# Lambda-layer bottleneck block with group normalization and a residual sum

A Trainium2 kernel in raw Bass, and a series of changes to it. Each change is traced through the code, then its result is given.

For each image the kernel normalizes `X` by groups, projects it to queries, keys and values, applies position and content lambdas over windows of `V`, and adds a final product to the residual. TensorE writes every product of the main part into three rotating `ring` tensors or, for the lambda sums, into two `acc` tensors; ScalarE and VectorE read them. `Uses` gives each named product a slot and a fill count, and `take` makes TensorE wait for the reader of the product three places earlier in the same order. The loop over images runs `lam` of one image, `front` of the next and `output` of the first, with the next image's `LEAD` products placed among the last output tiles. GpSimd splits the queries, adds its share of the output tiles and fills the content rows of `V`; semaphores counted per image order all engines and the loads and stores.

## The inputs

The reference program's inputs, by name, type and shape:

~~~text
x: float32 [32, 512, 64, 64]
L0_conv_conv1_w: float32 [128, 512]
L0_conv_bn1_g: float32 [128]
L0_conv_bn1_b: float32 [128]
L0_conv_bn1_m: float32 [128]
L0_conv_bn1_v: float32 [128]
L0_conv_q_w: float32 [64, 128]
L0_conv_bnq_g: float32 [64]
L0_conv_bnq_b: float32 [64]
L0_conv_bnq_m: float32 [64]
L0_conv_bnq_v: float32 [64]
L0_conv_k_w: float32 [16, 128]
L0_conv_v_w: float32 [32, 128]
L0_conv_bnv_g: float32 [32]
L0_conv_bnv_b: float32 [32]
L0_conv_bnv_m: float32 [32]
L0_conv_bnv_v: float32 [32]
L0_conv_emb: float32 [16, 15, 15]
L0_conv_bn2_g: float32 [128]
L0_conv_bn2_b: float32 [128]
L0_conv_bn2_m: float32 [128]
L0_conv_bn2_v: float32 [128]
L0_conv_conv3_w: float32 [512, 128]
L0_conv_bn3_g: float32 [512]
L0_conv_bn3_b: float32 [512]
L0_conv_bn3_m: float32 [512]
L0_conv_bn3_v: float32 [512]
~~~

## The kernel

This version passes the check below. Parts that the changes do not touch are left out, as marked.

~~~python
from contextlib import ExitStack
import concourse.bass as bass
from concourse import mybir
F32 = mybir.dt.float32
BF16 = mybir.dt.bfloat16
ALU = mybir.AluOpType
ACT = mybir.ActivationFunctionType
AX_X = mybir.AxisListType.X
P = 128
EPS = 1e-5
GROUPS = 32
R = 15
PAD = (R - 1) // 2
BY, BX = 8, 8
PIX = BY * BX
WY, WX = BY + R - 1, BX + R - 1
WIN = WY * WX
NT = 4
LASTW = WIN - (NT - 1) * P
NPART = 3
SPLIT = [(0, 0), (1, 0), (2, 0), (0, 1), (1, 1), (0, 2)]
CHUNK = 1024
STAT_STEPS = [4, 5, 6, 7, 9, 10, 11, 12]
GN_AFTER = {13: "gmean", 14: "gvar", 15: "bias1"}
ROWS = 2
PARTS = BY // ROWS
POOL_TILES = [1, 2, 4, 6, 8, 10, 12, 13]
EXP_AFTER = 3
SUM_AFTER = 1
VECTOR_PART = 1
WGEN_AT = [0, 3, 6, 9]
def front_order():
    return ["c0", "c1", "q0", "k0", "c2", "q1", "k1", "c3", "q2", "k2", "q3", "k3"]
def lambda_order(with_stats):
    order = []
    for i in range(16):
        if i < 15:
            order += [f"w{i + 1}.{part}" for part in range(PARTS)]
        if with_stats and i in GN_AFTER:
            order.append(GN_AFTER[i])
    return order
LEAD = [f"w0.{part}" for part in range(PARTS)] + ["cl"]
LEAD_AT = {12: 1, 13: 1, 14: 1, 15: 2}
def output_order(with_lead):
    order, lead = [], list(LEAD)
    for n in range(16):
        order.append(f"o{n // 4}.{n % 4}")
        for _ in range(LEAD_AT.get(n, 0) if with_lead else 0):
            order.append(lead.pop(0))
    return order
def lambda_block(nc, x, w1, bn1, wq, bnq, wk, wv, bnv, emb, bn2, w3, bn3, out):
    B, C, H, W = x.shape
    N = H * W
    CT = C // P
    MID = w1.shape[0]
    QC = wq.shape[0]
    DK = wk.shape[0]
    DV = wv.shape[0]
    HEADS = QC // DK
    KV = DV + DK
    NCH = N // CHUNK
    HALF = 512
    NBY, NXB = H // BY, W // BX
    XQ = 2
    NQ = NXB // XQ
    NBLK = NBY * XQ
    UNITS = NQ * NT
    assert MID == P and HEADS * DV == P and DV == 32 and NCH == 4 and CT == 4 and NQ == 4
    XM = (H + 2 * PAD + BY - 1) // BY
    WPAD = W + 2 * PAD
    PT = N // P
    CPG = C // GROUPS
    KC = LASTW + DK
    ECOLS = WX + BX
    EOFF = BX * WY
# ... lines 76 to 78 left out
    with ctx:
        def sb(name, shape, dt=F32):
            return ctx.enter_context(nc.sbuf_tensor(name, shape, dt))
        def sem(name):
            return ctx.enter_context(nc.semaphore(name))
        X = sb("X", [P, NCH, CT, CHUNK])
        region = sb("region", [P, 2 * NBLK * HEADS * PIX])
        Q = sb("Q", [len(SPLIT) * DK, HEADS, N], BF16)
        h2 = sb("h2", [P, N])
        V = sb("V", [P, NT, NXB, NBY * DV])
        vX = sb("vX", [W, BY, XM, DV])
        vD = nc.dram_tensor("v_windows", (WPAD, WY, NBY * DV), F32, kind="Internal").ap()
        vS = sb("vS", [P, PT, DV])
        kS = sb("kS", [P, PT, DK])
        T = sb("T", [P, CHUNK])
# ... lines 94 to 100 left out
        qD = nc.dram_tensor("q_parts", (QC, NPART, N), BF16, kind="Internal").ap()
        Epad = sb("Epad", [len(SPLIT) * DK, ECOLS * WY], BF16)
        Elast = sb("Elast", [len(SPLIT) * DK, PIX, P], BF16)
        vbias = sb("vbias", [P, DV])
        st = sb("st", [P, CT, 2 * NCH, 6])
        mv = sb("mv", [P, CT, 2])
# ... lines 107 to 111 left out
        gtmp = sb("gtmp", [P, CT])
        gve = sb("gve", [P, CT])
        gvar = sb("gvar", [P, CT])
        gsq = sb("gsq", [P, CT])
        rstd = sb("rstd", [P, CT])
        bnew = sb("bnew", [P, CT])
        rcur = sb("rcur", [P, CT])
        r1cur = sb("r1cur", [P, CT])
        bcur = sb("bcur", [P, CT])
        nb1 = sb("nb1", [P, 1])
        kst = sb("kst", [P, PT])
        clS = sb("clS", [DK, DV])
        zeros = sb("zeros", [DK, DV])
        Wt = region[:, :].rearrange("p (u b n) -> p u b n", u=2, n=HEADS * PIX)
        h1 = region[:, 0:2 * CHUNK].rearrange("p (u n) -> p u n", u=2)
        q0 = region[0:QC, 2 * CHUNK:2 * CHUNK + N // 2].bitcast(BF16)
        q12 = region[QC:2 * QC, 2 * CHUNK:2 * CHUNK + N].bitcast(BF16).rearrange("p (a n) -> p a n", a=2)
        r1 = region[QC:2 * QC, 2 * CHUNK + N:4 * CHUNK + N].rearrange("p (u n) -> p u n", u=2)
        Qv = Q[:, :, :].rearrange("p h (yb yo xb xo) -> p h xb yb yo xo", yo=BY, xb=NXB, xo=BX)
        h2v = h2[:, :].rearrange("p (y x) -> p y x", x=W)
        Vv = V[:, :, :, :].rearrange("p t xb (yb v) -> p t xb yb v", v=DV)
        o = 0
        w1r = region[:, o:o + C]; o += C
        w3r = region[:, o:o + CT * P].rearrange("p (t n) -> p t n", t=CT); o += CT * P
        wqr = region[0:QC, o:o + MID]; o += MID
        wkvr = region[0:KV, o:o + MID]; o += MID
        vbb = region[0:DV, o:o + P]; o += P
        NE = len(SPLIT) * DK
        RR = R * R
# ... lines 141 to 143 left out
        o += NPART * 128
        dlt = region[0:NE, o:o + DK]; o += DK
        Esel = region[0:NE, o:o + 128].bitcast(BF16)[:, 0:RR]; o += 128
        ring = [ctx.enter_context(nc.psum_tensor(f"ring{i}", [P, CHUNK], F32)) for i in range(3)]
        acc = [ctx.enter_context(nc.psum_tensor(f"acc{i}", [P, HALF], F32)) for i in range(2)]
# ... lines 149 to 195 left out
        HEAD = 1
        N_VOUT = -(-WY // BY)
        VEC_TILES = [n for n in range(NCH * CT) if n not in POOL_TILES]
        W_ACT = (PARTS - 1) * UNITS + 1
        NPOOL, NVEC = len(POOL_TILES), len(VEC_TILES)
        GN_USES = ["gmean", "gvar", "bias1"]
        FRONT = front_order()
        LAM = lambda_order(True)
        LAM_END = lambda_order(False)
        OUT = output_order(True)
        OUT_END = output_order(False)
        FIRST = len(GN_USES + FRONT + LEAD)
        PER = len(LAM) + len(FRONT) + len(OUT)
        assert PER % 3 == 0
        class Uses:
            def __init__(self, order, start, it):
                self.order, self.it = order, it
                self.at = {name: n for n, (name, _b) in enumerate(order)}
                self.start = start
            def slot(self, name):
                return (self.start + self.at[name]) % 3
            def full(self, name):
                return self.it * (PER // 3) + (self.start + self.at[name]) // 3 + 1
            def before(self, name):
                n = self.at[name] - 3
                return self.order[n] if n >= 0 else None
# ... lines 222 to 242 left out
        def images(order, b):
            return [(name, b) for name in order]
        def uses_before_loop():
            return Uses(images(GN_USES + FRONT + LEAD, 0), 0, 0)
        def uses_in_loop(b):
            order = [(name, b + 1 if name in GN_USES else b) for name in LAM] + images(FRONT, b + 1)
            return Uses(order + [(name, b + 1 if name in LEAD else b) for name in OUT], FIRST, b)
        def uses_after_loop():
            return Uses(images(LAM_END + OUT_END, B - 1), FIRST, B - 1)
        block = ctx.enter_context(nc.Block())
        @block.sync
        def _(sp):
            def load_x(b, j):
                sp.dma_start(X[:, j, :, :], xv[b, :, :, j * CHUNK:(j + 1) * CHUNK]).then_inc(x_in[j], 16)
            def store_q(b, j):
                sp.wait_ge(qparts_ready, b * NCH + j + 1)
                cols = slice(j * CHUNK, (j + 1) * CHUNK)
                sp.dma_start(qD[:, 0, cols], q0[:, cols]).then_inc(q_out, 16)
                sp.dma_start(qD[:, 1:NPART, cols], q12[:, :, cols]).then_inc(q_out, 16)
            def spread(b):
                sp.wait_ge(vx_ready, b * BY + BY)
                for a in range(0, WY, BY):
# ... lines 265 to 269 left out
                for g, (a, _e) in enumerate(SPLIT):
                    sp.dma_start(Q[g * DK:(g + 1) * DK, :, :],
                                 qD[:, a, :].rearrange("(h k) n -> k h n", k=DK)).then_inc(q_in, 16)
                sp.wait_ge(v_out, b * (16 * N_VOUT) + 16 * N_VOUT)
                row = NBY * DV
# ... lines 275 to 279 left out
            def during_lambda(b, last):
                if not last:
                    for j in range(NCH):
                        sp.wait_ge(out_done[j], b * (16 * CT) + HEAD)
                        load_x(b + 1, j)
            def during_output(b):
                for j in range(NCH):
                    for t in range(CT):
                        n = j * CT + t
                        if n in POOL_TILES:
                            sp.wait_ge(pool_out, b * NPOOL + HEAD + POOL_TILES.index(n) + 1)
                        else:
                            sp.wait_ge(out_ready, b * NVEC + VEC_TILES.index(n) + 1)
                        sp.dma_start(ov[b, :, t, j * CHUNK:(j + 1) * CHUNK],
                                     X[:, j, t, :]).then_inc(out_done[j], 16)
            def reload(b, j):
                sp.dma_start(X[:, j, :, :], xv[b, :, :, j * CHUNK:(j + 1) * CHUNK]).then_inc(res_in[j], 16)
# ... lines 297 to 301 left out
            sp.dma_start(wqr, wq).then_inc(setup_in, 16)
            sp.dma_start(wkvr[0:DV, :], wv).then_inc(setup_in, 16)
            sp.dma_start(wkvr[DV:KV, :], wk).then_inc(setup_in, 16)
            for g in range(len(SPLIT)):
                sp.dma_start(emb6[g * DK:(g + 1) * DK, :], emb.rearrange("k a b -> k (a b)")).then_inc(setup_in, 16)
            sp.wait_ge(setup_pool, 1)
            for n, (bn, size) in enumerate([(bn1, MID), (bn2, P), (bnq, QC), (bnv, DV)]):
# ... lines 309 to 316 left out
            for g, (_a, e) in enumerate(SPLIT):
                sp.dma_start(Esel[g * DK:(g + 1) * DK, :], epart[e][g * DK:(g + 1) * DK, :]).then_inc(setup_edma, 16)
            sp.wait_ge(setup_zero, 1)
            for x0 in (0, PAD + W):
                for a in range(0, WY, BY):
                    n = min(BY, WY - a)
                    sp.dma_start(vD[x0:x0 + PAD, a:a + n, :],
                                 vX[0:PAD, 0:n, 0:NBY, :].rearrange("x r m v -> x r (m v)")).then_inc(setup_vd, 16)
            sp.wait_ge(setup_vd, 2 * N_VOUT * 16)
            for j in range(NCH):
# ... lines 327 to 342 left out
            for j in range(NCH):
                sp.wait_ge(out_done[j], e * (16 * CT) + HEAD)
                reload(e, j)
            during_output(e)
            for j in range(NCH):
                sp.wait_ge(out_done[j], B * 16 * CT + HEAD)
        N_SETUP_IN = 16 * (5 + len(SPLIT) + 16 + 4 * CT)
        @block.tensor
        def _(pe):
            def take(u, name):
                s = u.slot(name)
                prior = u.before(name)
                if prior:
                    pe.wait_ge(*moved(*prior))
                return ring[s], ring_full[s]
            def gn_product(u, b, name):
                if name == "gmean":
                    pe.wait_ge(stats_ready, b * 2 + 1)
                    dst, full = take(u, name)
                    nc.tensor.matmul(dst[:, 0:CT], grp[:, :], mv[:, :, 0], start=True, stop=True).then_inc(full, 1)
                elif name == "gvar":
                    pe.wait_ge(stats_ready, b * 2 + 2)
                    dst, full = take(u, name)
                    nc.tensor.matmul(dst[:, 0:CT], grp[:, :], gve[:, :], start=True, stop=True).then_inc(full, 1)
                else:
                    pe.wait_ge(w1e_ready, b + 1)
                    dst, full = take(u, name)
                    for c in range(CT):
# ... lines 371 to 373 left out
            def front(u, b):
                for name in FRONT:
                    kind, j = name[0], int(name[1])
                    if kind == "c":
                        if j == 0:
                            for i in range(NCH):
                                pe.wait_ge(x_in[i], b * 16 + 16)
                        dst, full = take(u, name)
                        for hh in range(CHUNK // HALF):
                            for c in range(CT):
                                last = nc.tensor.matmul(dst[:, hh * HALF:(hh + 1) * HALF], w1e[:, c, :],
                                                        X[:, j, c, hh * HALF:(hh + 1) * HALF],
                                                        start=(c == 0), stop=(c == CT - 1))
                        last.then_inc(full, 1)
                    elif kind == "q":
                        pe.wait_ge(h1_ready, b * NCH + j + 1)
                        dst, full = take(u, name)
                        for hh in range(CHUNK // HALF):
                            last = nc.tensor.matmul(dst[0:QC, hh * HALF:(hh + 1) * HALF], wqT[:, :],
                                                    h1[:, j % 2, hh * HALF:(hh + 1) * HALF], start=True, stop=True)
                        last.then_inc(full, 1)
                    else:
                        dst, full = take(u, name)
                        for i in range(CHUNK // P):
                            last = nc.tensor.matmul(dst[:, i * KV:(i + 1) * KV], h1[:, j % 2, i * P:(i + 1) * P],
                                                    wkvT[:, :], start=True, stop=True)
                        last.then_inc(full, 1)
            def weights(u, i, part):
                q, t = divmod(i, NT)
                dst, full = take(u, f"w{i}.{part}")
                n = HEADS * NBLK
                for k in range(ROWS * BX):
                    yo, xo = part * ROWS + k // BX, k % BX
                    if t < NT - 1:
                        e0 = EOFF + t * P - xo * WY - yo
                        lhsT = Epad[:, e0:e0 + P]
                    else:
                        lhsT = Elast[:, yo * BX + xo, :]
                    last = nc.tensor.matmul(dst[:, k * n:(k + 1) * n], lhsT,
                                            Qv[:, :, XQ * q:XQ * (q + 1), :, yo, xo],
                                            start=(k * n % HALF == 0), stop=True, skip_group_check=True)
                last.then_inc(full, 1)
            def lead(u, b, name):
                if name == "cl":
                    pe.wait_ge(soft_ready, b * NCH + NCH)
                    dst, full = take(u, name)
                    for i in range(PT):
                        last = nc.tensor.matmul(dst[0:DK, 0:DV], kS[:, i, :], vS[:, i, :],
                                                start=(i == 0), stop=(i == PT - 1))
                    last.then_inc(full, 1)
                else:
                    if name == LEAD[0]:
                        pe.wait_ge(q_in, b * (16 * len(SPLIT)) + 16 * len(SPLIT))
                    weights(u, 0, LEAD.index(name))
            def lam(u, b, with_stats):
                pe.wait_ge(whole_sum, b * NVEC + HEAD)
                pe.wait_ge(cl_ready, b + 1)
                pe.wait_ge(v_in, b * (16 * NT) + 16 * NT)
                for i in range(UNITS):
                    q, t = divmod(i, NT)
                    k = P if t < NT - 1 else KC
                    pe.wait_ge(w_by_act, b * W_ACT + (PARTS - 1) * (i + 1) + 1)
                    if i:
                        pe.wait_ge(w_by_dve, b * (UNITS - 1) + i)
                    if i == NT - 1:
                        pe.wait_ge(content_ready, b + 1)
                    for blk in range(NBLK):
                        if i < UNITS - 1 and blk in WGEN_AT:
                            weights(u, i + 1, WGEN_AT.index(blk))
                        xbi, yb = divmod(blk, NBY)
                        if t == 0 and yb == 0:
                            pe.wait_ge(h2_ready, b * NXB + HEAD + max(XQ * (q - 1) + xbi + 1, 0))
                        for h in range(HEADS):
                            last = nc.tensor.matmul(acc[xbi][h * DV:(h + 1) * DV, yb * PIX:(yb + 1) * PIX],
                                                    Vv[0:k, t, XQ * q + xbi, yb, :],
                                                    Wt[0:k, (i + 1) % 2, blk, h * PIX:(h + 1) * PIX],
                                                    start=(t == 0 and yb == 0), stop=(t == NT - 1),
                                                    skip_group_check=True)
                        if yb == NBY - 1:
                            last.then_inc(half_done, 1)
                    if with_stats and i in GN_AFTER:
                        gn_product(u, b + 1, GN_AFTER[i])
            def output(u, b, order):
                pe.wait_ge(h2_ready, b * NXB + HEAD + NXB)
                for name in order:
                    if name in LEAD:
                        lead(u, b + 1, name)
                        continue
                    j, t = (int(a) for a in name[1:].split("."))
                    dst, full = take(u, name)
                    for hh in range(CHUNK // HALF):
                        n0 = j * CHUNK + hh * HALF
                        last = nc.tensor.matmul(dst[:, hh * HALF:(hh + 1) * HALF], w3T[:, t, :],
                                                h2[:, n0:n0 + HALF], start=True, stop=True)
                    last.then_inc(full, 1)
            pe.wait_ge(setup_scaled, 1)
            pe.wait_ge(setup_pool, 3)
            for c in range(CT):
                nc.tensor.matmul(ring[0][:, c * P:(c + 1) * P], w1r[:, c * P:(c + 1) * P], ident[:, :],
# ... lines 473 to 477 left out
            nc.tensor.matmul(ring[1][:, QC:QC + KV], wkvr, ident[0:KV, 0:KV], start=True, stop=True)
            nc.tensor.matmul(ring[1][:, P:P + DV], vbb, ident[0:DV, 0:DV], start=True, stop=True).then_inc(setup_pe, 1)
            u = uses_before_loop()
            for name in GN_USES:
# ... lines 482 to 493 left out
        def move_weights(engine_copy, u, i, part):
            m = P if i % NT < NT - 1 else KC
            n = ROWS * BX
            src = ring[u.slot(f"w{i}.{part}")][0:m, :].rearrange("m (k h b) -> m h b k", k=n, h=HEADS)
            dst = Wt[0:m, (i + 1) % 2, :, :].rearrange("m b (h y k) -> m h b y k", h=HEADS, k=n)[:, :, :, part, :]
            return engine_copy(dst, src)
        @block.scalar
        def _(act):
            def full(u, name):
                act.wait_ge(ring_full[u.slot(name)], u.full(name))
                return ring[u.slot(name)]
            def sqrt_of_var(b):
                act.wait_ge(gvar_ready, b + 1)
                nc.scalar.activation(gsq[:, :], gvar[:, :], ACT.Sqrt).then_inc(sqrt_done, 1)
            def front(u, b):
                for name in FRONT:
                    kind, j = name[0], int(name[1])
                    if kind == "c":
                        if j == 0:
                            act.wait_ge(nb1_ready, b + 1)
                        if j >= 2:
                            act.wait_ge(ring_full[u.slot(f"k{j - 2}")], u.full(f"k{j - 2}"))
                        src = full(u, name)
                        nc.scalar.activation(h1[:, j % 2, :], src[:, :], ACT.Relu, bias=nb1[:, 0:1])\
                            .then_inc(h1_ready, 1)
                    elif kind == "q":
                        src = full(u, name)
                        nc.scalar.activation(q0[:, j * CHUNK:(j + 1) * CHUNK], src[0:QC, :], ACT.Identity,
                                             bias=pbi[0:QC, 2:3]).then_inc(qh_ready, 1)
                    else:
                        act.wait_ge(r1_ready, b * NCH + j + 1)
                        nc.scalar.copy(q12[:, 0, j * CHUNK:(j + 1) * CHUNK], r1[:, j % 2, :]).then_inc(qm_done, 1)
                        if j:
                            softmax_exp(b, j - 1)
                act.wait_ge(vs_ready, b * NCH + NCH)
                for r in range(BY):
                    m0 = 0 if r >= PAD else 1
                    y0 = m0 * BY + r - PAD
                    odd = y0 % 2
                    nc.scalar.copy(vX[:, r, m0:m0 + NBY, :],
                                   vS[W * odd:W * (odd + 1), y0 // 2:PT:BY // 2, :]).then_inc(vx_ready, 1)
                    if r == EXP_AFTER:
                        softmax_exp(b, NCH - 1)
            def softmax_exp(b, j):
                cols = slice(j * (CHUNK // P), (j + 1) * (CHUNK // P))
                act.wait_ge(kmax_done, b * NCH + j + 1)
                nc.scalar.activation(kS[:, cols, :], kS[:, cols, :], ACT.Exp).then_inc(kexp_done, 1)
            def lead(u, name):
                src = full(u, name)
                if name == "cl":
                    nc.scalar.copy(clS[:, :], src[0:DK, 0:DV]).then_inc(cl_ready, 1)
                else:
                    move_weights(nc.scalar.copy, u, 0, LEAD.index(name)).then_inc(w_by_act, 1)
            def lam(u, b, with_stats):
                act.wait_ge(pool_out, b * NPOOL + HEAD)
                def move(i):
                    for part in range(PARTS):
                        if part != VECTOR_PART:
                            full(u, f"w{i}.{part}")
                            move_weights(nc.scalar.copy, u, i, part).then_inc(w_by_act, 1)
                for i in range(UNITS):
                    if i < UNITS - 1:
                        move(i + 1)
                    q, t = divmod(i, NT)
                    if t == NT - 1:
                        for xbi in range(XQ):
                            act.wait_ge(half_done, b * (XQ * UNITS) + XQ * i + xbi + 1)
                            x0 = (q * XQ + xbi) * BX
                            nc.scalar.activation(h2v[:, :, x0:x0 + BX],
                                                 acc[xbi][:, :].rearrange("p (y x) -> p y x", x=BX), ACT.Relu,
                                                 bias=pbi[:, 1:2], scale=psc[:, 1:2]).then_inc(h2_ready, 1)
                    if with_stats and GN_AFTER.get(i) == "gvar":
                        sqrt_of_var(b + 1)
            def output(u, b, order):
                for name in order:
                    if name in LEAD:
                        lead(u, name)
                        continue
                    j, t = (int(a) for a in name[1:].split("."))
                    if j * CT + t in POOL_TILES:
                        i = POOL_TILES.index(j * CT + t)
                        act.wait_ge(half_sum, b * NPOOL + HEAD + i + 1)
                        nc.scalar.activation(h1[:, i % 2, :], h1[:, i % 2, :], ACT.Relu,
                                             bias=bcur[:, t:t + 1]).then_inc(half_relu, 1)
# ... lines 578 to 595 left out
        def _(dve):
            class Chain:
                def __init__(self, base):
                    self.base, self.n = base, 0
                def __call__(self, ins):
                    self.n += 1
                    ins.then_inc(dve_link, 1)
                    dve.wait_ge(dve_link, self.base + self.n)
            def full(u, name):
                dve.wait_ge(ring_full[u.slot(name)], u.full(name))
                return ring[u.slot(name)]
            def stats_part(b, n):
                j, hh = divmod(n, 2)
                if hh == 0:
                    dve.wait_ge(x_in[j], b * 16 + 16)
                for c in range(CT):
                    last = nc.vector.bn_stats(st[:, c, n, :], X[:, j, c, hh * HALF:(hh + 1) * HALF])
                return last
            def newton(chain, v, r, t):
                chain(nc.vector.tensor_tensor(t, r, r, ALU.mult))
                chain(nc.vector.tensor_tensor(t, t, v, ALU.mult))
                chain(nc.vector.tensor_scalar(t, t, -0.5, 1.5, ALU.mult, ALU.add))
                chain(nc.vector.tensor_tensor(r, r, t, ALU.mult))
            def gn_aggregate(chain, b, last):
                chain(last)
                nc.vector.memset(gtmp[:, :], 0.0)
                for c in range(CT):
                    done = nc.vector.bn_aggr(mv[:, c, :], st[:, c, :, :].rearrange("p a s -> p (a s)"))
                done.then_inc(stats_ready, 1)
            def gn_mean(chain, u, b):
                src = full(u, "gmean")
                nc.vector.tensor_copy(gmean[:, :], src[:, 0:CT]).then_inc(gmean_ready, 1)
                dve.wait_ge(gmean_ready, b + 1)
                chain(nc.vector.tensor_tensor(gtmp[:, :], mv[:, :, 0], gmean[:, :], ALU.subtract))
                chain(nc.vector.tensor_tensor(gtmp[:, :], gtmp[:, :], gtmp[:, :], ALU.mult))
                nc.vector.tensor_tensor(gve[:, :], gtmp[:, :], mv[:, :, 1], ALU.add).then_inc(stats_ready, 1)
            def gn_var(chain, u, b):
                src = full(u, "gvar")
                nc.vector.tensor_scalar(gvar[:, :], src[:, 0:CT], EPS, None, ALU.add).then_inc(gvar_ready, 1)
                dve.wait_ge(sqrt_done, b + 1)
                chain(nc.vector.reciprocal(rstd[:, :], gsq[:, :]))
                newton(chain, gvar[:, :], rstd[:, :], gtmp[:, :])
                for c in range(CT):
                    last = nc.vector.tensor_scalar(w1e[:, c, :], w1T[:, c, :], rstd[:, c:c + 1], None, ALU.mult)
                last.then_inc(w1e_ready, 1)
                chain(nc.vector.tensor_tensor(gtmp[:, :], gmean[:, :], rstd[:, :], ALU.mult))
                chain(nc.vector.tensor_tensor(bnew[:, :], pbi[:, 4:8], gtmp[:, :], ALU.subtract))
            def gn_bias(u, b):
                src = full(u, "bias1")
                nc.vector.tensor_tensor(nb1[:, :], pbi[:, 0:1], src[:, 0:1], ALU.subtract).then_inc(nb1_ready, 1)
            def keep_for_output(chain):
                chain(nc.vector.tensor_copy(rcur[:, :], rstd[:, :]))
                chain(nc.vector.tensor_scalar(r1cur[:, :], rstd[:, :], 1.0, None, ALU.add))
                chain(nc.vector.tensor_copy(bcur[:, :], bnew[:, :]))
            def front(chain, u, b):
                for name in FRONT:
                    kind, j = name[0], int(name[1])
                    if kind == "q":
                        src = full(u, name)
                        dve.wait_ge(qh_ready, b * NCH + j + 1)
                        if j >= 2:
                            dve.wait_ge(qparts_ready, b * NCH + j - 1)
                        nc.vector.scalar_tensor_tensor(r1[:, j % 2, :], src[0:QC, :], pbi[0:QC, 2:3],
                                                       q0[:, j * CHUNK:(j + 1) * CHUNK],
                                                       ALU.add, ALU.subtract).then_inc(r1_ready, 1)
                    elif kind == "k":
                        src = full(u, name)
                        n = CHUNK // P
                        kv = src[:, 0:n * KV].rearrange("p (n c) -> p n c", c=KV)
                        chain(nc.vector.tensor_copy(kS[:, j * n:(j + 1) * n, :], kv[:, :, DV:KV]))
                        nc.vector.tensor_tensor(vS[:, j * n:(j + 1) * n, :], kv[:, :, 0:DV],
                                                vbias[:, :].unsqueeze(1).to_broadcast([P, n, DV]),
                                                ALU.add).then_inc(vs_ready, 1)
                        softmax_max(chain, j)
                        if j:
                            softmax_sum(chain, b, j - 1)
            def k_chunk(j):
                n = CHUNK // P
                k, m = kS[:, j * n:(j + 1) * n, :], kst[:, j * n:(j + 1) * n]
                return k, m, m.unsqueeze(2).to_broadcast([P, n, DK])
            def softmax_max(chain, j):
                k, m, spread = k_chunk(j)
                chain(nc.vector.reduce_max(m, k, AX_X))
                nc.vector.tensor_tensor(k, k, spread, ALU.subtract).then_inc(kmax_done, 1)
            def softmax_sum(chain, b, j):
                k, m, spread = k_chunk(j)
                dve.wait_ge(kexp_done, b * NCH + j + 1)
                chain(nc.vector.reduce_sum(m, k, AX_X))
                chain(nc.vector.reciprocal(m, m))
                nc.vector.tensor_tensor(k, k, spread, ALU.mult).then_inc(soft_ready, 1)
            def lam(chain, u, b, with_stats):
                def move(i):
                    full(u, f"w{i}.{VECTOR_PART}")
                    move_weights(nc.vector.tensor_copy, u, i, VECTOR_PART).then_inc(w_by_dve, 1)
                dve.wait_ge(pool_out, b * NPOOL + HEAD)
                for i in range(UNITS):
                    if i < UNITS - 1:
                        move(i + 1)
                    if with_stats and i in STAT_STEPS:
                        n = STAT_STEPS.index(i)
                        last = stats_part(b + 1, n)
                        if n == len(STAT_STEPS) - 1:
                            gn_aggregate(chain, b + 1, last)
                    if with_stats:
                        if GN_AFTER.get(i) == "gmean":
                            gn_mean(chain, u, b + 1)
                        if GN_AFTER.get(i) == "gvar":
                            gn_var(chain, u, b + 1)
                        if GN_AFTER.get(i) == "bias1":
                            gn_bias(u, b + 1)
            def output(chain, u, b, softmax):
                for n in range(NCH * CT):
                    j, t = divmod(n, CT)
                    if t == 0:
                        dve.wait_ge(res_in[j], b * 16 + 16)
                    src = full(u, f"o{j}.{t}")
                    if n in POOL_TILES:
                        i = POOL_TILES.index(n)
                        if i >= 2:
                            dve.wait_ge(pool_out, b * NPOOL + HEAD + i - 1)
                        nc.vector.scalar_tensor_tensor(h1[:, i % 2, :], X[:, j, t, :], rcur[:, t:t + 1],
                                                       src[:, :], ALU.mult, ALU.add).then_inc(half_sum, 1)
                    else:
                        i = VEC_TILES.index(n)
                        if i:
                            dve.wait_ge(out_ready, b * NVEC + i)
                        nc.vector.scalar_tensor_tensor(T[:, :], X[:, j, t, :], r1cur[:, t:t + 1], src[:, :],
                                                       ALU.mult, ALU.add).then_inc(whole_sum, 1)
                        dve.wait_ge(whole_sum, b * NVEC + HEAD + i + 1)
                        nc.vector.scalar_tensor_tensor(X[:, j, t, :], T[:, :], bcur[:, t:t + 1], X[:, j, t, :],
                                                       ALU.add, ALU.max).then_inc(out_ready, 1)
                    if softmax and n == SUM_AFTER:
                        softmax_sum(chain, b + 1, NCH - 1)
                dve.wait_ge(out_ready, b * NVEC + NVEC)
                dve.wait_ge(half_relu, b * NPOOL + NPOOL)
            dve.sem_inc(whole_sum, HEAD)
            dve.sem_inc(half_sum, HEAD)
            chain = Chain(0)
            nc.vector.memset(vX[:, :, :, :], 0.0).then_inc(setup_zero, 1)
            chain(nc.vector.memset(Epad[:, :], 0.0))
            chain(nc.vector.memset(Elast[:, :, :], 0.0))
            dve.wait_ge(setup_in, N_SETUP_IN)
            g, be, m, v = (par[:, a, :] for a in range(4))
            nc.vector.tensor_scalar(v, v, EPS, None, ALU.add).then_inc(setup_dve, 1)
            dve.wait_ge(setup_act, 1)
            chain(nc.vector.reciprocal(g8[:, 0, :], psc[:, :]))
# ... lines 742 to 748 left out
            nc.vector.tensor_scalar(wqr, wqr, psc[0:QC, 2:3], None, ALU.mult)
            chain(nc.vector.tensor_scalar(wkvr[0:DV, :], wkvr[0:DV, :], psc[0:DV, 3:4], None, ALU.mult))
            nc.vector.tensor_copy(vbb, pbi[0:DV, 3:4].to_broadcast([DV, P])).then_inc(setup_scaled, 1)
            chain(nc.vector.tensor_copy(epart[0], emb6))
            chain(nc.vector.tensor_tensor(eres, emb6, epart[0], ALU.subtract))
# ... lines 754 to 760 left out
            nc.vector.tensor_copy(wkvT[:, :], ring[1][:, QC:QC + KV])
            chain(nc.vector.tensor_copy(vbias[:, :], ring[1][:, P:P + DV]))
            dve.wait_ge(setup_edma, 16 * len(SPLIT))
            chain(nc.vector.tensor_copy(Epad[:, EOFF:EOFF + R * WY].rearrange("p (b a) -> p b a", a=WY)[:, :, 0:R],
                                        Esel.rearrange("p (a b) -> p b a", a=R)))
            dve.wait_ge(setup_pool, 4)
            for yo in range(BY):
                for xo in range(BX):
                    e0 = EOFF + (NT - 1) * P - xo * WY - yo
                    nc.vector.tensor_copy(Elast[:, yo * BX + xo, DK:KC], Epad[:, e0:e0 + LASTW])
            chain(nc.vector.tensor_copy(Elast[:, :, 0:DK], dlt.unsqueeze(1).to_broadcast([NE, PIX, DK])))
            u = uses_before_loop()
            for n in range(8):
                last = stats_part(0, n)
            gn_aggregate(chain, 0, last)
            gn_mean(chain, u, 0)
            gn_var(chain, u, 0)
            gn_bias(u, 0)
            keep_for_output(chain)
            front(chain, u, 0)
            softmax_sum(chain, 0, NCH - 1)
            pre = chain.n
            LOOP_LINKS = 29
            with dve.Fori(0, B - 1) as b:
                chain = Chain(b * LOOP_LINKS + pre)
                u = uses_in_loop(b)
                lam(chain, u, b, True)
                front(chain, u, b + 1)
                output(chain, u, b, True)
                keep_for_output(chain)
                assert chain.n == LOOP_LINKS, chain.n
            chain = Chain((B - 1) * LOOP_LINKS + pre)
            u = uses_after_loop()
            lam(chain, u, B - 1, False)
            output(chain, u, B - 1, False)
        @block.gpsimd
        def _(pool):
            nc.gpsimd.memset(par[:, :, :], 1.0).then_inc(setup_pool, 1)
            nc.gpsimd.memset(ident[:, :], 0.0).then_inc(setup_pool, 1)
            pool.wait_ge(setup_pool, 2)
            nc.gpsimd.affine_select(out=ident[:, :], in_=ident[:, :], compare_op=ALU.not_equal, fill=1.0, base=0,
                                    pattern=[[-1, P]], channel_multiplier=1).then_inc(setup_pool, 1)
            nc.gpsimd.memset(dlt, 0.0).then_inc(setup_gp, 1)
            n = 1
            for g in range(NPART):
                pool.wait_ge(setup_gp, n)
                nc.gpsimd.affine_select(out=dlt, in_=dlt, compare_op=ALU.not_equal, fill=1.0, base=-g * DK,
                                        pattern=[[-1, DK]], channel_multiplier=1).then_inc(setup_gp, 1)
                n += 1
            nc.gpsimd.memset(grp[:, :], 1.0 / CPG).then_inc(setup_gp, 1)
            nc.gpsimd.memset(zeros[:, :], 0.0).then_inc(setup_gp, 1)
            n += 2
            gv = grp[:, :].rearrange("p (a c) -> p a c", c=CPG)
            pool.wait_ge(setup_gp, n)
            nc.gpsimd.affine_select(out=gv, in_=gv, compare_op=ALU.is_ge, fill=0.0, base=0,
                                    pattern=[[-CPG, P // CPG], [0, CPG]], channel_multiplier=1).then_inc(setup_gp, 1)
            n += 1
            pool.wait_ge(setup_gp, n)
            nc.gpsimd.affine_select(out=gv, in_=gv, compare_op=ALU.is_ge, fill=0.0, base=CPG - 1,
                                    pattern=[[CPG, P // CPG], [0, CPG]], channel_multiplier=-1).then_inc(setup_pool, 1)
            def split_q(b, outputs, after_content):
                pool.wait_ge(pool_out, outputs * NPOOL + HEAD)
                if after_content:
                    pool.wait_ge(content_ready, b)
                for j in range(NCH):
                    cols = slice(j * CHUNK, (j + 1) * CHUNK)
                    pool.wait_ge(qm_done, b * NCH + j + 1)
                    nc.gpsimd.tensor_tensor(q12[:, 1, cols], r1[:, j % 2, :], q12[:, 0, cols], ALU.subtract)\
                        .then_inc(qparts_ready, 1)
            def output(b, splits):
                pool.wait_ge(qparts_ready, splits * NCH)
                for i, n in enumerate(POOL_TILES):
                    j, t = divmod(n, CT)
                    pool.wait_ge(half_relu, b * NPOOL + i + 1)
                    nc.gpsimd.tensor_tensor(X[:, j, t, :], X[:, j, t, :], h1[:, i % 2, :], ALU.add)\
                        .then_inc(pool_out, 1)
            def content(b):
                pool.wait_ge(cl_ready, b + 1)
                spread, none = (a[:, :].unsqueeze(1).to_broadcast([DK, NXB * NBY, DV]) for a in (clS, zeros))
                nc.gpsimd.tensor_tensor(V[0:DK, NT - 1, :, :].rearrange("k xb (yb v) -> k (xb yb) v", v=DV),
                                        spread, none, ALU.add).then_inc(content_ready, 1)
            pool.sem_inc(pool_out, HEAD)
            split_q(0, 0, False)
            pool.wait_ge(qparts_ready, NCH)
            content(0)
            with pool.Fori(0, B - 1) as b:
                split_q(b + 1, b, True)
                output(b, b + 2)
                pool.wait_ge(pool_out, b * NPOOL + NPOOL + HEAD)
                content(b + 1)
            output(B - 1, B)
_IN = ["x"] + ["L0_conv_" + n for n in (
    "conv1_w bn1_g bn1_b bn1_m bn1_v q_w bnq_g bnq_b bnq_m bnq_v k_w v_w bnv_g bnv_b bnv_m bnv_v emb "
    "bn2_g bn2_b bn2_m bn2_v conv3_w bn3_g bn3_b bn3_m bn3_v").split()]
def kernel(**inputs):
    import numpy as np
    import concourse.bacc as bacc
    from concourse.bass_utils import run_bass_kernel_spmd
    nc = bacc.Bacc("TRN2", target_bir_lowering=False, num_devices=1, dynamic_dma_scratch_size=1024)
    arrays, ap = {}, {}
    for name in _IN:
        a = np.ascontiguousarray(inputs[name])
        arrays[name + "_dram"] = a
        ap[name.replace("L0_conv_", "")] = nc.dram_tensor(name + "_dram", a.shape, mybir.dt.from_np(a.dtype),
                                                          kind="ExternalInput").ap()
    out = nc.dram_tensor("out_dram", inputs["x"].shape, F32, kind="ExternalOutput").ap()
# ... lines 867 to 872 left out
~~~

## The check

Each version is built for the chip and then run in the instruction-level simulator with its race detector on. The run must end, and the outputs must be finite and agree with the reference within bounds. A version can fail by a data race (a PSUM bank conflict among them), a semaphore race, a deadlock, NaN or inf, wrong values, a read of memory that it has not written, or a refusal by the build. The simulator fills memory that was never written with NaN and refuses most reads of bytes that still belong to an earlier tile.

## Change 1, to the kernel above

~~~diff
--- before.py
+++ after.py
@@ -808,8 +808,7 @@
                                         pattern=[[-1, DK]], channel_multiplier=1).then_inc(setup_gp, 1)
                 n += 1
             nc.gpsimd.memset(grp[:, :], 1.0 / CPG).then_inc(setup_gp, 1)
-            nc.gpsimd.memset(zeros[:, :], 0.0).then_inc(setup_gp, 1)
-            n += 2
+            n += 1
             gv = grp[:, :].rearrange("p (a c) -> p a c", c=CPG)
             pool.wait_ge(setup_gp, n)
             nc.gpsimd.affine_select(out=gv, in_=gv, compare_op=ALU.is_ge, fill=0.0, base=0,
@@ -836,9 +835,9 @@
                         .then_inc(pool_out, 1)
             def content(b):
                 pool.wait_ge(cl_ready, b + 1)
-                spread, none = (a[:, :].unsqueeze(1).to_broadcast([DK, NXB * NBY, DV]) for a in (clS, zeros))
-                nc.gpsimd.tensor_tensor(V[0:DK, NT - 1, :, :].rearrange("k xb (yb v) -> k (xb yb) v", v=DV),
-                                        spread, none, ALU.add).then_inc(content_ready, 1)
+                nc.gpsimd.tensor_copy(V[0:DK, NT - 1, :, :].rearrange("k xb (yb v) -> k (xb yb) v", v=DV),
+                                      clS[:, :].unsqueeze(1).to_broadcast([DK, NXB * NBY, DV]))\
+                    .then_inc(content_ready, 1)
             pool.sem_inc(pool_out, HEAD)
             split_q(0, 0, False)
             pool.wait_ge(qparts_ready, NCH)
~~~

The change drops the `zeros` memset, lowers the `setup_gp` count to match, and has `content` fill the rows of `V` by a broadcast `tensor_copy` of `clS` instead of an addition. Two things are to be checked: whether each later `setup_gp` wait still equals the increments issued before it, and whether the copy gives `V[0:DK, NT - 1]` the same values under the same `cl_ready` and `content_ready` order.

`nc.gpsimd.memset(dlt, 0.0)` brings `setup_gp` to 1 with `n = 1`. The three passes of `for g in range(NPART)` each wait for `n`, add one increment and raise `n`, so both reach 4. The memset of `grp` is the fifth increment and `n += 1` makes 5, the value the first `affine_select` on `gv` waits for. It adds the sixth, and the second waits for 6. Every wait equals the increments before it.

`content` waits for `cl_ready` at `b + 1`, which ScalarE's copy into `clS` raises. `V` and `clS` are both F32, and the broadcast lays the same [DK, DV] block over 64 positions, so copying gives what adding zero gave, without `zeros`.

The copy raises `content_ready` once per image, and TensorE waits for `b + 1` at `i == NT - 1`, before it reads those rows. The rows are free by then: the new image's `cl` product follows the old image's `lam` on TensorE, where the Trainium skill's TensorE page says matmuls complete in program order.

Verdict: it passes the check.

Result: the version passed the check.

## Change 2, to the kernel above

~~~diff
--- before.py
+++ after.py
@@ -426,7 +426,6 @@
                         pe.wait_ge(q_in, b * (16 * len(SPLIT)) + 16 * len(SPLIT))
                     weights(u, 0, LEAD.index(name))
             def lam(u, b, with_stats):
-                pe.wait_ge(whole_sum, b * NVEC + HEAD)
                 pe.wait_ge(cl_ready, b + 1)
                 pe.wait_ge(v_in, b * (16 * NT) + 16 * NT)
                 for i in range(UNITS):
~~~

The change removes the TensorE wait on `whole_sum` at the head of `lam`. Two things are to be checked: whether VectorE's read of the `ring` tensor holding `o3.3` is ordered before the first `lam` uses, for which `before` returns None, and whether `w_by_act` and `cl_ready` order the reads of `w0.3` and `cl` before those same uses.

Tile 15 is not in `POOL_TILES`, so VectorE reads `o3.3` in the `scalar_tensor_tensor` that writes `T` and raises `whole_sum`. `OUT` ends with `o3.3`, `w0.3`, `cl`, at indices 93 to 95 of the iteration's 96 uses. With `FIRST` = 20 they hold slots 2, 0 and 1. The next use, `w1.0`, takes slot 2 again, and `before` returns None for it, so `take` waits for nothing.

What TensorE still waits for is `cl_ready`, `v_in` and `w_by_act`. The loads of `V` follow `vx_ready`, a product of `front`, which VectorE runs before `output`. Behind the other two, the newest VectorE read is that of `o3.2`, for which `take` of `w0.3` waited. ScalarE's own last `half_sum` wait is for tile 13. So `w1.0` can write `ring[2]` while VectorE still reads `o3.3`.

Slots 0 and 1 are ordered, by `w_by_act` at `b` * 49 + 4 and `cl_ready` at `b + 1`. For slot 2, the Trainium skill's PSUM page says such a write and read on one bank and quadrant collide unarbitrated.

Verdict: it fails with a data race.

Result: the version failed with a data race.

~~~text
PsumBankConflict: PSUM bank conflict (core 0): PE WRITE(ring2) and the earlier DVE READ(ring2) both use PSUM bank 4, partitions 0-31, and nothing orders them: the earlier instruction is DVE instruction #308 and engine PE is only synchronized with DVE instructions through #306. Two engines may not access one 2048-byte PSUM bank within the same 32-partition quadrant at the same time, reads included and whether or not their bytes overlap (here partitions 0-127 on DVE and 0-127 on PE): the bank is one single-ported RAM per partition and the hardware does not arbitrate. On trn2 the NEFF runs to completion and NRT reports TRAINIUM_NC_ERROR_TYPE_PSUM_COLLISION (NRT_EXEC_COMPLETED_WITH_ERR, code 1004), a colliding read can return corrupted data and a colliding Activation or DVE write is mostly dropped; measured for every pairing of a PE write, an Activation read or write and a DVE read or write in one block, clean across quadrants and across banks. Order the two with a semaphore wait, or put them on different banks. (neuron-cc's scheduler fences such pairs, in a pass concourse does not run; Tile serializes the accesses to each PSUM bank.)
[cut]
~~~

## Change 3, on top of change 1

~~~diff
--- before.py
+++ after.py
@@ -24,9 +24,7 @@
 GN_AFTER = {13: "gmean", 14: "gvar", 15: "bias1"}
 ROWS = 2
 PARTS = BY // ROWS
-POOL_TILES = [1, 2, 4, 6, 8, 10, 12, 13]
-EXP_AFTER = 3
-SUM_AFTER = 1
+POOL_TILES = [1, 2, 4, 5, 7, 8, 10, 11, 13]
 VECTOR_PART = 1
 WGEN_AT = [0, 3, 6, 9]
 def front_order():
@@ -121,7 +119,6 @@
         nb1 = sb("nb1", [P, 1])
         kst = sb("kst", [P, PT])
         clS = sb("clS", [DK, DV])
-        zeros = sb("zeros", [DK, DV])
         Wt = region[:, :].rearrange("p (u b n) -> p u b n", u=2, n=HEADS * PIX)
         h1 = region[:, 0:2 * CHUNK].rearrange("p (u n) -> p u n", u=2)
         q0 = region[0:QC, 2 * CHUNK:2 * CHUNK + N // 2].bitcast(BF16)
@@ -426,7 +423,6 @@
                         pe.wait_ge(q_in, b * (16 * len(SPLIT)) + 16 * len(SPLIT))
                     weights(u, 0, LEAD.index(name))
             def lam(u, b, with_stats):
-                pe.wait_ge(whole_sum, b * NVEC + HEAD)
                 pe.wait_ge(cl_ready, b + 1)
                 pe.wait_ge(v_in, b * (16 * NT) + 16 * NT)
                 for i in range(UNITS):
@@ -532,8 +528,7 @@
                     odd = y0 % 2
                     nc.scalar.copy(vX[:, r, m0:m0 + NBY, :],
                                    vS[W * odd:W * (odd + 1), y0 // 2:PT:BY // 2, :]).then_inc(vx_ready, 1)
-                    if r == EXP_AFTER:
-                        softmax_exp(b, NCH - 1)
+                softmax_exp(b, NCH - 1)
             def softmax_exp(b, j):
                 cols = slice(j * (CHUNK // P), (j + 1) * (CHUNK // P))
                 act.wait_ge(kmax_done, b * NCH + j + 1)
@@ -669,6 +664,7 @@
                         softmax_max(chain, j)
                         if j:
                             softmax_sum(chain, b, j - 1)
+                softmax_sum(chain, b, NCH - 1)
             def k_chunk(j):
                 n = CHUNK // P
                 k, m = kS[:, j * n:(j + 1) * n, :], kst[:, j * n:(j + 1) * n]
@@ -703,7 +699,7 @@
                             gn_var(chain, u, b + 1)
                         if GN_AFTER.get(i) == "bias1":
                             gn_bias(u, b + 1)
-            def output(chain, u, b, softmax):
+            def output(u, b):
                 for n in range(NCH * CT):
                     j, t = divmod(n, CT)
                     if t == 0:
@@ -724,8 +720,6 @@
                         dve.wait_ge(whole_sum, b * NVEC + HEAD + i + 1)
                         nc.vector.scalar_tensor_tensor(X[:, j, t, :], T[:, :], bcur[:, t:t + 1], X[:, j, t, :],
                                                        ALU.add, ALU.max).then_inc(out_ready, 1)
-                    if softmax and n == SUM_AFTER:
-                        softmax_sum(chain, b + 1, NCH - 1)
                 dve.wait_ge(out_ready, b * NVEC + NVEC)
                 dve.wait_ge(half_relu, b * NPOOL + NPOOL)
             dve.sem_inc(whole_sum, HEAD)
@@ -778,7 +772,6 @@
             gn_bias(u, 0)
             keep_for_output(chain)
             front(chain, u, 0)
-            softmax_sum(chain, 0, NCH - 1)
             pre = chain.n
             LOOP_LINKS = 29
             with dve.Fori(0, B - 1) as b:
@@ -786,13 +779,13 @@
                 u = uses_in_loop(b)
                 lam(chain, u, b, True)
                 front(chain, u, b + 1)
-                output(chain, u, b, True)
+                output(u, b)
                 keep_for_output(chain)
                 assert chain.n == LOOP_LINKS, chain.n
             chain = Chain((B - 1) * LOOP_LINKS + pre)
             u = uses_after_loop()
             lam(chain, u, B - 1, False)
-            output(chain, u, B - 1, False)
+            output(u, B - 1)
         @block.gpsimd
         def _(pool):
             nc.gpsimd.memset(par[:, :, :], 1.0).then_inc(setup_pool, 1)
~~~

The change gives GpSimd nine output tiles, moves the last softmax chunk into `front`, and removes `zeros` and the `whole_sum` wait in `lam`. Two things are to be checked: whether VectorE's read of `o3.3` precedes the `lam` write that reuses its `ring` tensor, and whether the moved `softmax_exp` and `softmax_sum` keep `kexp_done` reachable and `chain.n` at `LOOP_LINKS`.

The nine tiles leave VectorE alone with 0, 3, 6, 9, 12, 14 and 15, so it still reads `o3.3` itself, raising `whole_sum`. `LEAD_AT` keeps `OUT` ending in `o3.3`, `w0.3`, `cl`, at positions 113, 114 and 115 counted from `FIRST` = 20, which are slots 2, 0 and 1. `w1.0` stands at 116, slot 2, as the first use of the next order, so `before` gives None.

ScalarE reads `w0.3` and `cl`, and `w_by_act` and `cl_ready` report that. Its last wait on VectorE in `output` is `half_sum` for tile 13, and `take` of `w0.3` covers only `o3.2`. Neither chain contains the read of `o3.3`. TensorE can therefore fill `ring[2]` during that read, which the Trainium skill's PSUM page lists as a bank collision that the hardware does not hold off.

The softmax move is sound. The last `softmax_exp` waits for the fourth `kmax_done`, issued before VectorE waits for the fourth `kexp_done`. The chain counts 13 links outside `front` and 16 inside, which is 29.

Verdict: it fails with a data race.

Result: the version failed with a data race.

~~~text
PsumBankConflict: PSUM bank conflict (core 0): PE WRITE(ring2) and the earlier DVE READ(ring2) both use PSUM bank 4, partitions 0-31, and nothing orders them: the earlier instruction is DVE instruction #307 and engine PE is only synchronized with DVE instructions through #305. Two engines may not access one 2048-byte PSUM bank within the same 32-partition quadrant at the same time, reads included and whether or not their bytes overlap (here partitions 0-127 on DVE and 0-127 on PE): the bank is one single-ported RAM per partition and the hardware does not arbitrate. On trn2 the NEFF runs to completion and NRT reports TRAINIUM_NC_ERROR_TYPE_PSUM_COLLISION (NRT_EXEC_COMPLETED_WITH_ERR, code 1004), a colliding read can return corrupted data and a colliding Activation or DVE write is mostly dropped; measured for every pairing of a PE write, an Activation read or write and a DVE read or write in one block, clean across quadrants and across banks. Order the two with a semaphore wait, or put them on different banks. (neuron-cc's scheduler fences such pairs, in a pass concourse does not run; Tile serializes the accesses to each PSUM bank.)
[cut]
~~~

## Change 4, on top of change 1

~~~diff
--- before.py
+++ after.py
@@ -40,7 +40,7 @@
             order.append(GN_AFTER[i])
     return order
 LEAD = [f"w0.{part}" for part in range(PARTS)] + ["cl"]
-LEAD_AT = {12: 1, 13: 1, 14: 1, 15: 2}
+LEAD_AT = {13: 1, 14: 1, 15: 3}
 def output_order(with_lead):
     order, lead = [], list(LEAD)
     for n in range(16):
@@ -121,7 +121,6 @@
         nb1 = sb("nb1", [P, 1])
         kst = sb("kst", [P, PT])
         clS = sb("clS", [DK, DV])
-        zeros = sb("zeros", [DK, DV])
         Wt = region[:, :].rearrange("p (u b n) -> p u b n", u=2, n=HEADS * PIX)
         h1 = region[:, 0:2 * CHUNK].rearrange("p (u n) -> p u n", u=2)
         q0 = region[0:QC, 2 * CHUNK:2 * CHUNK + N // 2].bitcast(BF16)
@@ -426,7 +425,6 @@
                         pe.wait_ge(q_in, b * (16 * len(SPLIT)) + 16 * len(SPLIT))
                     weights(u, 0, LEAD.index(name))
             def lam(u, b, with_stats):
-                pe.wait_ge(whole_sum, b * NVEC + HEAD)
                 pe.wait_ge(cl_ready, b + 1)
                 pe.wait_ge(v_in, b * (16 * NT) + 16 * NT)
                 for i in range(UNITS):
@@ -532,8 +530,7 @@
                     odd = y0 % 2
                     nc.scalar.copy(vX[:, r, m0:m0 + NBY, :],
                                    vS[W * odd:W * (odd + 1), y0 // 2:PT:BY // 2, :]).then_inc(vx_ready, 1)
-                    if r == EXP_AFTER:
-                        softmax_exp(b, NCH - 1)
+                softmax_exp(b, NCH - 1)
             def softmax_exp(b, j):
                 cols = slice(j * (CHUNK // P), (j + 1) * (CHUNK // P))
                 act.wait_ge(kmax_done, b * NCH + j + 1)
@@ -669,6 +666,7 @@
                         softmax_max(chain, j)
                         if j:
                             softmax_sum(chain, b, j - 1)
+                softmax_sum(chain, b, NCH - 1)
             def k_chunk(j):
                 n = CHUNK // P
                 k, m = kS[:, j * n:(j + 1) * n, :], kst[:, j * n:(j + 1) * n]
@@ -703,7 +701,7 @@
                             gn_var(chain, u, b + 1)
                         if GN_AFTER.get(i) == "bias1":
                             gn_bias(u, b + 1)
-            def output(chain, u, b, softmax):
+            def output(u, b):
                 for n in range(NCH * CT):
                     j, t = divmod(n, CT)
                     if t == 0:
@@ -724,8 +722,6 @@
                         dve.wait_ge(whole_sum, b * NVEC + HEAD + i + 1)
                         nc.vector.scalar_tensor_tensor(X[:, j, t, :], T[:, :], bcur[:, t:t + 1], X[:, j, t, :],
                                                        ALU.add, ALU.max).then_inc(out_ready, 1)
-                    if softmax and n == SUM_AFTER:
-                        softmax_sum(chain, b + 1, NCH - 1)
                 dve.wait_ge(out_ready, b * NVEC + NVEC)
                 dve.wait_ge(half_relu, b * NPOOL + NPOOL)
             dve.sem_inc(whole_sum, HEAD)
@@ -778,7 +774,6 @@
             gn_bias(u, 0)
             keep_for_output(chain)
             front(chain, u, 0)
-            softmax_sum(chain, 0, NCH - 1)
             pre = chain.n
             LOOP_LINKS = 29
             with dve.Fori(0, B - 1) as b:
@@ -786,13 +781,13 @@
                 u = uses_in_loop(b)
                 lam(chain, u, b, True)
                 front(chain, u, b + 1)
-                output(chain, u, b, True)
+                output(u, b)
                 keep_for_output(chain)
                 assert chain.n == LOOP_LINKS, chain.n
             chain = Chain((B - 1) * LOOP_LINKS + pre)
             u = uses_after_loop()
             lam(chain, u, B - 1, False)
-            output(chain, u, B - 1, False)
+            output(u, B - 1)
         @block.gpsimd
         def _(pool):
             nc.gpsimd.memset(par[:, :, :], 1.0).then_inc(setup_pool, 1)
~~~

The change shifts three of the `LEAD` products later in `output_order`, moves the last softmax chunk into `front`, and removes `zeros` and the `whole_sum` wait in `lam`. Two things are to be checked: whether the last three `ring` uses of `OUT` are all read before `lam` refills them, and whether the moved `softmax_sum` and `softmax_exp` keep `kexp_done` reachable and `chain.n` at `LOOP_LINKS`.

With `LEAD_AT` as `{13: 1, 14: 1, 15: 3}`, `OUT` ends in `o3.3`, `w0.2`, `w0.3`, `cl`, at positions 112 to 115 counted from `FIRST` = 20. Their slots are 1, 2, 0 and 1. `cl` stands three places after `o3.3`, so its `take` waits on `moved` for `o3.3` before writing slot 1. The last three uses are all read by ScalarE. TensorE waits for `cl_ready` at `b + 1`, and for `w_by_act` at `b` * 49 + 4, which counts all four moves of `w0`, before `weights(u, i + 1, ...)` at `blk` 0. The three uses of `lam` without a `before` thus refill slots already read.

ScalarE runs the last `softmax_exp` after its eight copies into `vX`, waiting on the fourth `kmax_done` of the image. VectorE issues that in `softmax_max` for `j` = 3, ahead of its wait for the fourth `kexp_done`, so neither engine waits on the other in a circle. Per trip the chain has 1 + 2 + 7 + 3 links outside `front` and 8 + 8 inside: 29. The call removed before the loop is now inside `front`, so `pre` counts the same links.

Verdict: it passes the check.

Result: the version passed the check.

## Change 5, on top of change 4

~~~diff
--- before.py
+++ after.py
@@ -24,9 +24,7 @@
 GN_AFTER = {13: "gmean", 14: "gvar", 15: "bias1"}
 ROWS = 2
 PARTS = BY // ROWS
-POOL_TILES = [1, 2, 4, 6, 8, 10, 12, 13]
-EXP_AFTER = 3
-SUM_AFTER = 1
+POOL_TILES = [1, 2, 4, 5, 7, 8, 10, 11, 13]
 VECTOR_PART = 1
 WGEN_AT = [0, 3, 6, 9]
 def front_order():
~~~

The change sets `POOL_TILES` to nine tiles, leaving seven for VectorE alone, and deletes the constants `EXP_AFTER` and `SUM_AFTER`. Two things are to be checked: whether each half of `h1` is released through `pool_out` before its next writer with an odd number of tiles per image, and whether every wait on `half_sum`, `half_relu`, `pool_out`, `whole_sum` and `out_ready` follows the new `NPOOL` and `NVEC`.

Within an image, half `i % 2` of `h1` is written again two tiles later, and VectorE then waits for `pool_out` at `b * NPOOL + HEAD + i - 1`, which includes GpSimd's addition for index `i` - 2. Index 8 (tile 13) ends in half 0 and index 7 in half 1. Before the next image touches those columns, VectorE and ScalarE both wait in `lam` for `pool_out` at `b * NPOOL + HEAD`, which counts all nine additions of every earlier image. Parity across images therefore does not matter.

`NPOOL, NVEC = len(POOL_TILES), len(VEC_TILES)` give 9 and 7. Each image raises `half_sum`, `half_relu` and `pool_out` nine times, and `whole_sum` and `out_ready` seven times. The printed waits use a multiple of `NPOOL` or `NVEC`, plus an index in the same list where they name one tile, with `HEAD` added where `sem_inc` added it. SP picks `pool_out` or `out_ready` per tile from that list.

Tile 15 remains VectorE's, and `o3.3` still stands three uses before `cl`, whose `take` waits for its read. The version it starts from no longer reads `EXP_AFTER` or `SUM_AFTER`.

Verdict: it passes the check.

Result: the version passed the check.

## Change 6, to the kernel above

~~~diff
--- before.py
+++ after.py
@@ -808,8 +808,7 @@
                                         pattern=[[-1, DK]], channel_multiplier=1).then_inc(setup_gp, 1)
                 n += 1
             nc.gpsimd.memset(grp[:, :], 1.0 / CPG).then_inc(setup_gp, 1)
-            nc.gpsimd.memset(zeros[:, :], 0.0).then_inc(setup_gp, 1)
-            n += 2
+            n += 1
             gv = grp[:, :].rearrange("p (a c) -> p a c", c=CPG)
             pool.wait_ge(setup_gp, n)
             nc.gpsimd.affine_select(out=gv, in_=gv, compare_op=ALU.is_ge, fill=0.0, base=0,
~~~

The change deletes the GpSimd memset of `zeros` and raises the `setup_gp` count `n` by one instead of two. Two things are to be checked: whether every buffer that `content` reads, `clS` and `zeros`, has been written before its `tensor_tensor` runs, and whether the remaining `setup_gp` waits equal the increments issued before them.

`content` waits for `cl_ready` at `b + 1`, raised by ScalarE's copy that fills `clS[:, :]`, so the first operand is written before GpSimd reads it. The second operand, `none`, is `zeros` broadcast to `[DK, NXB * NBY, DV]`. `sb("zeros", [DK, DV])` only reserves the bytes. The line that gave them a value was `nc.gpsimd.memset(zeros[:, :], 0.0)`, which the diff deletes, while `content` still names the tensor.

The first use comes before the loop: `split_q(0, 0, False)`, the wait on `qparts_ready` at 4, then `content(0)`. Its `tensor_tensor` adds `clS` to [DK, DV] values that were never written. On a chip the sum would carry whatever SBUF held there into the content rows of `V`.

The counts are in order. `dlt` gives one `setup_gp` increment, the three selects bring it to 4, the memset of `grp` makes 5, and the two selects on `gv` wait for 5 and 6. The semaphores are all satisfied, so execution reaches the read of the unfilled `zeros`.

Verdict: it reads memory that it has not written, or goes out of bounds.

Result: the version read memory that it had not written, or went out of bounds.

~~~text
RuntimeError: Attempt to read data for sbuf tensor zeros (id: 44) accessed memory that's uninitialized
~~~
